# A change to a kernel

A Trainium2 kernel in raw Bass for eight cores. Each change is traced through the code before it is run; then its result is given, and at the end why.

## The inputs

The reference program's inputs, by name, type and shape, before any split over the cores:

~~~text
L0_attn_x: float32 [4, 1024, 256]
L0_attn_Wq: float32 [256, 256]
L0_attn_bq: float32 [256]
L0_attn_Wk: float32 [256, 256]
L0_attn_bk: float32 [256]
L0_attn_Wv: float32 [256, 256]
L0_attn_bv: float32 [256]
L0_attn_W1: float32 [256, 256]
L0_attn_b1: float32 [256]
L0_attn_W2: float32 [1024, 256]
L0_attn_b2: float32 [1024]
L0_attn_W3: float32 [256, 1024]
L0_attn_b3: float32 [256]
L0_ffn_Wq: float32 [256, 256]
L0_ffn_Wk: float32 [256, 256]
L0_ffn_Wv: float32 [256, 256]
L0_ffn_Wo: float32 [256, 256]
L0_ffn_g1: float32 [256]
L0_ffn_b1: float32 [256]
L0_ffn_g2: float32 [256]
L0_ffn_b2: float32 [256]
L0_ffn_Wg: float32 [256, 8]
L0_ffn_W1: float32 [8, 256, 128]
L0_ffn_W2: float32 [8, 128, 256]
~~~

## The kernel

This version passes the check below. Parts that the changes do not touch are left out, as marked.

~~~python
import math
from contextlib import ExitStack
import concourse.bass as bass
from concourse import mybir
ACT = mybir.ActivationFunctionType
ALU = mybir.AluOpType
AX = mybir.AxisListType
F32 = mybir.dt.float32
F32R = mybir.dt.float32r
BF16 = mybir.dt.bfloat16
U32 = mybir.dt.uint32
CORES = 8
P = 128
NB, S, D = 4, 1024, 256
HID = 1024
NH, DK = 16, 16
NE, EH = 8, 128
T = S // P
K = D // P
HALF = 512
C = S // HALF
TH = T // C
M2 = HID // P
LN_EPS = 1e-5
NORM_FLOOR = 1e-24
PARTS = 2
NPOS = 3
STACK = NPOS * DK
SHIFT_ROWS = 2
ROWS = 64
RING = 10
SLOTS = 4
VW = 32
QUARTER = HALF // 4
class LayerNorm:
    def __init__(self, sb, nc, name, mhalf, groups, once=None, twice=0):
# ... lines 37 to 43 left out
        self.stats_done = nc.alloc_semaphore(f"{name}_stats_done")
        self.moments_done = nc.alloc_semaphore(f"{name}_moments_done")
        self.spread_done = nc.alloc_semaphore(f"{name}_spread_done")
        self.rstd_ready = nc.alloc_semaphore(f"{name}_rstd_ready")
    def tile_stats(self, dve, t, src):
        dve.bn_stats(self.stats[:, t, :], src).then_inc(self.stats_done, 1)
    def moments(self, dve, g):
        some = self.groups[g]
        dve.wait_ge(self.stats_done, some.stop)
        for t in some:
            dve.bn_aggr(self.mean_var[:, t, :], self.stats[:, t, :]).then_inc(self.moments_done, 1)
        dve.wait_ge(self.moments_done, some.stop)
        tiles = slice(some.start, some.stop)
        for u in self.columns[g]:
            scale, add = ((1.0, LN_EPS), (1.0 + LN_EPS, LN_EPS * LN_EPS))[u]
            dve.tensor_scalar(self.spread[:, tiles, u], self.mean_var[:, tiles, 1], scale, add, ALU.mult, ALU.add)\
                .then_inc(self.spread_done, 1)
    def roots(self, pool, g):
        some, columns = self.groups[g], self.columns[g]
        tiles, factors = slice(some.start, some.stop), slice(columns[0], columns[-1] + 1)
        pool.wait_ge(self.spread_done, sum(len(c) for c in self.columns[:g + 1]))
        pool.tensor_tensor(self.rstd[:, tiles, factors], self.spread[:, tiles, factors],
                           self.mhalf[:, 0:len(some) * len(columns)].rearrange("p (t u) -> p t u", u=len(columns)),
                           ALU.pow).then_inc(self.rstd_ready, 1)
    def wait_roots(self, eng, g):
        eng.wait_ge(self.rstd_ready, g + 1)
    def normalise(self, dve, t, dst, src, factor=0):
        return dve.tensor_scalar(dst, src, self.mean_var[:, t, 0:1], self.rstd[:, t, factor:factor + 1],
                                 ALU.subtract, ALU.mult)
def three_products(pe, out, w, m, first, last):
    pe.matmul(out, w[0], m[0], start=first, stop=False)
    pe.matmul(out, w[0], m[1], start=False, stop=False)
    return pe.matmul(out, w[1], m[0], start=False, stop=last)
def build(nc, a, out):
    with ExitStack() as ctx:
        def sb(name, shape, dt=F32):
            return ctx.enter_context(nc.sbuf_tensor(name, shape, dt))
        size = {F32: 4, F32R: 4, BF16: 2}
        def region(*layers):
            held, buffers = [], []
            for layer in layers:
                held.append(sum(math.prod(shape[1:]) * size[dt] for _, shape, dt in layer))
            for layer in layers[:-1]:
                with ExitStack() as layer_ctx:
                    buffers += [layer_ctx.enter_context(nc.sbuf_tensor(*buffer)) for buffer in layer]
            buffers += [sb(*buffer) for buffer in layers[-1]]
            if held[-1] < max(held):
                sb(f"{layers[-1][0][0]}_room", [P, (max(held) - held[-1]) // 4])
            return buffers
        def weight_pair(name, shape):
            hi = sb(f"{name}_hi", shape, F32R)
            lo, raw = region([(f"{name}_lo", shape, F32R)], [(f"{name}_raw", shape, F32)])
            return (hi, lo), raw
        def flat(buffer):
            return buffer[:, :, :].rearrange("p a b -> p (a b)")
        def semaphore(name):
            return nc.alloc_semaphore(name)
        ident = sb("ident", [P, P])
# ... lines 102 to 152 left out
        negated = flat(squares)[0:SHIFT_ROWS * TH, 0:2 * P].bitcast(F32R).rearrange("r (u p) -> r u p", u=2)
# ... lines 154 to 158 left out
        banks = ctx.enter_context(nc.psum_tensor("banks", [P, 8, HALF], F32))
        X, Y = 0, 4
        maxima = sb("maxima", [P, 2, TH])
        shift_parts = sb("shift_parts", [P, 2, SHIFT_ROWS * TH], F32R)
# ... lines 163 to 177 left out
        loaded = {n: semaphore(f"{n}_loaded") for n in weights if n != "WqkT"}
        wqk_loaded = [semaphore(f"wqk_loaded{k}") for k in range(K)]
        turn = {n: i for i, n in enumerate(loaded)}
        first_hi_cut, first_cut = semaphore("wqk_hi_cut"), semaphore("wqk_cut")
        hi_cut, later_cut = (semaphore(f"weights_{n}") for n in ("hi_cut", "later_cut"))
        def load_weights(eng, n):
            eng.dma_start(weights[n][2][:, :, :], a[n].rearrange("(k p) n -> p k n", p=P))\
                .then_inc(loaded[n], 16)
        def cut_weights_hi(act, n):
            hi, lo, raw = weights[n]
            act.wait_ge(loaded[n], 16)
            act.activation(hi[:, :, :], raw[:, :, :], ACT.Copy).then_inc(hi_cut, 1)
        def cut_weights_lo(eng, n):
            hi, lo, raw = weights[n]
            eng.wait_ge(hi_cut, turn[n] + 1)
            eng.tensor_tensor(lo[:, :, :], raw[:, :, :], hi[:, :, :].bitcast(F32), ALU.subtract)\
                .then_inc(later_cut, 1)
        def wait_weights(pe, n):
            pe.wait_ge(later_cut, turn[n] + 1)
        ident_zeroed, ident_ready = semaphore("ident_zeroed"), semaphore("ident_ready")
        consts, ones_set = semaphore("consts_loaded"), semaphore("v_ones_set")
        rows_loaded, rows_spread, rows_copied = (semaphore(f"bias_rows_{n}") for n in ("loaded", "spread", "copied"))
# ... lines 200 to 207 left out
        x_loaded = [semaphore(f"x_loaded{g}") for g in range(PAIRS)]
        x_normed = semaphore("x_normed")
        xT_ready, xT_hi, xT_lo = (semaphore(f"xT_{n}") for n in ("ready", "hi", "lo"))
        qk_ready, qk_biased = semaphore("qk_ready"), semaphore("qk_biased")
        squared, floored, rnorm_ready = semaphore("squared"), semaphore("floored"), semaphore("rnorm_ready")
        q_scaled = semaphore("q_scaled")
        v_ready, v_hi, v_lo = semaphore("v_ready"), semaphore("v_hi"), semaphore("v_lo")
        fold_ready, fold_hi, fold_lo = semaphore("fold_ready"), semaphore("fold_hi"), semaphore("fold_lo")
        w1_rows_loaded, moved = semaphore("w1_rows_loaded"), semaphore("b1_moved_steps")
        qkT_ready, qkT_hi, qkT_lo = (semaphore(f"qkT_{n}") for n in ("ready", "hi", "lo"))
        tile_ready, f32_done = semaphore("tile_ready"), semaphore("f32_done")
        hi_done, lo_done = semaphore("hi_done"), semaphore("lo_done")
        o_ready, den_inverted, o_done = semaphore("o_ready"), semaphore("den_inverted"), semaphore("o_done")
        h3_ready, h3_biased, h3_normed = semaphore("h3_ready"), semaphore("h3_biased"), semaphore("h3_normed")
        x1_done = semaphore("x1_done")
        prepared, rows_zeroed = semaphore("buffers_prepared"), semaphore("last_rows_zeroed")
        wo_last_loaded, last_ready = semaphore("wo_last_loaded"), semaphore("last_heads_ready")
        wo_added, last_added = semaphore("wo_added"), semaphore("last_heads_added")
        last_scaled, last_part_added = semaphore("last_head_scaled"), semaphore("last_head_part_added")
        a_normed, z_done = semaphore("a_normed"), semaphore("z_done")
        unit_hi, rest_done, again_done = semaphore("unit_hi"), semaphore("rest_done"), semaphore("unit_again")
        unit_ready = semaphore("unit_ready")
        av_ready, av_copied, vh_ready = semaphore("av_ready"), semaphore("av_copied"), semaphore("vh_ready")
        q_loaded = [semaphore(f"q_loaded{n}") for n in range(SLOTS)]
        k_loaded = [semaphore(f"k_loaded{n}") for n in range(SLOTS)]
        shift_loaded = [semaphore(f"shift_loaded{n}") for n in range(SLOTS)]
        max_ready, max_read = semaphore("max_ready"), semaphore("max_read")
        shift_hi_done, shift_cut = semaphore("shift_hi_done"), semaphore("shift_cut")
        negated_done = semaphore("negated_done")
        st_ready, exp_done, pv_done = semaphore("st_ready"), semaphore("exp_done"), semaphore("pv_done")
        o_copied = semaphore("o_copied")
        inv_done = semaphore("inv_done")
        aoT_ready = semaphore("aoT_ready")
        aoT_hi, aoT_lo = semaphore("aoT_hi"), semaphore("aoT_lo")
        wo_ready, m_normed = semaphore("wo_ready"), semaphore("m_normed")
        xfT_ready, xf_done, xf_hi, xf_lo = (semaphore(f"xf_{n}") for n in ("ready", "done", "hi", "lo"))
        gate_ready, choose, gap_exp_done = semaphore("gate_ready"), semaphore("choose"), semaphore("gap_exp_done")
        up_ready, up_hi, up_lo = semaphore("up_ready"), semaphore("up_hi"), semaphore("up_lo")
        down_ready, y_summed, y_normed = semaphore("down_ready"), semaphore("y_summed"), semaphore("y_normed")
        part_scaled, part_added = semaphore("part_scaled"), semaphore("part_added")
        out_done, out_stored = semaphore("out_done"), semaphore("out_stored")
        CUT_P = [0, T]
        CUT_H1 = [2 * T, 2 * T + K + M2]
        CUT_H2 = [2 * T + K, 2 * T + 2 * K + M2]
        CUT_A = 2 * (T + K + M2)
        def bank_of(n):
            if n < 2 * T:
                return X + n % 4
            for c in range(C):
                if CUT_H1[c] <= n < CUT_H1[c] + K:
                    return Y + n - CUT_H1[c]
            return Y + (n - CUT_H2[0]) % 4 if n < CUT_H1[1] else X + (n - CUT_H2[1]) % 4
        AX_BANK = (X, Y + 2)
        UNITS = ((1, 0, 0, 2), (1, 1, 0, 3), (0, 0, 0, 0), (0, 1, 0, 1), (1, 0, 1, 2), (1, 1, 1, 3))
        EARLY_UNITS = 4
        AV_BANK = (4, 5, 0, 1)
        AGAIN_AT = (1, 2)
        def unit_block(n, at):
            which, m, c, _ = UNITS[n]
            return key_blocks[c][:, NPOS * m + at, :] if which else query_blocks[m][:, at, :]
        ST, ST_BANKS, PV = 4, 3, 7
        DIRECT = 2
        WO_BANK, LAST_BANK = 2, ((1, 6, 2, 0), (5, 3, 1, 6))
        GATE_BANK, UP_BANK, DOWN_BANK, FINAL_BANK = 6, (7, 0, 1), (2, 4), (7, 0, 1, 4)
        def last_out(n, t):
            return banks[:, LAST_BANK[n][t], 0:D]
        def max_bank_turns():
            yield from (("tile", 0, q) for q in range(TH))
            yield "maxima", 0
            yield from (("tile", 1, q) for q in range(TH))
            for j in range(NH - 2):
                yield "tile", j + 2, 0
                yield "maxima", j + 1
                yield "tile", j + 2, 1
                yield "tile", j + 2, 2
                if j > 0:
                    yield "head", j - 1
                yield "tile", j + 2, 3
            yield from (("maxima", NH - 1), ("head", NH - 3), ("head", NH - 2), ("head", NH - 1))
        TURNS = list(max_bank_turns())
        STEP = {turn: n + 1 for n, turn in enumerate(TURNS)}
        READ = {turn: n + 1 for n, turn in enumerate(t for t in TURNS if t[0] != "maxima")}
        LATE_BANK = {STEP["head", NH - 3]: 3, STEP["head", NH - 2]: 0, STEP["head", NH - 1]: 4}
        def max_bank(step):
            return LATE_BANK.get(step, 2 * ((step - 1) % 2))
        def wait_turn(eng, step):
            turn = TURNS[step - 1]
            if turn[0] == "maxima":
                eng.wait_ge(negated_done, turn[1] + 1)
            else:
                eng.wait_ge(max_read, READ[turn])
        def key_tile(s):
            return s // 2 + TH * (s % 2)
        def group_rows(g, many):
            return slice(ROWS * g, ROWS * g + many)
# ... lines 303 to 306 left out
        def _(sp):
            def load_keys(j, c):
                m, row, to = j // (NH // K), DK * (j % (NH // K)), ROWS * c
                sp.dma_start(k_stack[to:to + STACK, j % SLOTS, :].bitcast(F32),
                             key_blocks[c][row:row + DK, NPOS * m:NPOS * m + NPOS, :].bitcast(F32))\
                    .then_inc(k_loaded[j % SLOTS], 16)
            def load_queries(j):
                m, row = j // (NH // K), DK * (j % (NH // K))
                for g in range(2):
                    sp.dma_start(q_stack[ROWS * g:ROWS * g + STACK, j % SLOTS, :].bitcast(F32),
                                 query_blocks[m][row:row + DK, :, :].bitcast(F32)).then_inc(q_loaded[j % SLOTS], 16)
            def load_shift(j):
                sp.wait_ge(negated_done, j + 1)
                for g in range(2):
                    row = ROWS * g + STACK
                    sp.dma_start(q_stack[row:row + SHIFT_ROWS, j % SLOTS, :].bitcast(F32), negated[:, j % 2, :].bitcast(F32))\
                        .then_inc(shift_loaded[j % SLOTS], 16)
            def load_rows(g):
                two = slice(pairs[g].start, pairs[g].stop)
                sp.dma_start(x_in[:, two, :], xb[:, two, :]).then_inc(x_loaded[g], 16)
# ... lines 327 to 346 left out
            def wait_unit(n):
                sp.wait_ge(rest_done, n + 1)
                sp.wait_ge(again_done, n + 1)
# ... lines 350 to 382 left out
        def _(pool):
            pool.memset(mhalf[:, :], -0.5).then_inc(ident_zeroed, 1)
            pool.memset(ident[:, :], 0.0).then_inc(ident_zeroed, 1)
            pool.wait_ge(ident_zeroed, 2)
            pool.affine_select(out=ident[:, :], in_=ident[:, :], compare_op=ALU.not_equal, fill=1.0, base=0,
                               pattern=[[-1, P]], channel_multiplier=1).then_inc(ident_ready, 1)
            pool.memset(ones_line[:, :], 1.0).then_inc(ident_ready, 1)
# ... lines 390 to 421 left out
            cut_weights_lo(pool, "Uo")
            def cut_shift(j):
                parts = shift_parts[:, j % 2, :].rearrange("p (n t) -> p n t", n=SHIFT_ROWS)
                pool.wait_ge(max_read, READ["tile", j, TH - 1])
                if j >= 2:
                    pool.wait_ge(max_ready, STEP["maxima", j - 2])
                pool.tensor_copy(parts[:, 0, :], maxima[:, j % 2, :]).then_inc(shift_hi_done, 1)
                pool.wait_ge(shift_hi_done, j + 1)
                pool.tensor_tensor(parts[:, 1, :], maxima[:, j % 2, :], parts[:, 0, :].bitcast(F32), ALU.subtract)\
                    .then_inc(shift_cut, 1)
            def head_values(j):
                if j >= 2:
                    pool.wait_ge(pv_done, 4 * (j - 1))
                pool.tensor_copy(vh[:, j % 2, :, 0:DK], rows_v[:, :, DK * j:DK * j + DK]).then_inc(vh_ready, 1)
            pool.wait_ge(av_copied, T // 2)
            pool.wait_ge(prepared, 4)
            pool.memset(o_rows[:, :, D - DIRECT * DK:D], 0.0).then_inc(rows_zeroed, 1)
            for j in range(NH):
                cut_shift(j)
# ... lines 441 to 449 left out
            for e in range(NE - 1):
                pool.wait_ge(part_scaled, 2 * (e + 1))
                if e > 0:
                    pool.wait_ge(part_added, e)
                pool.tensor_tensor(y_rows[:, late, :], moe_part[:, e % 2, :, :], (y_rows if e else z)[:, late, :],
                                   ALU.add).then_inc(part_added, 1)
            for t in range(TH):
                ln_o.roots(pool, t)
        @block.scalar
        def _(act):
            def cut_hi(n, hi):
                act.wait_ge(f32_done, n + 1)
                act.activation(hi, f32[:, n % 2, :], ACT.Copy).then_inc(hi_done, 1)
            def make(n, bank, func, **kw):
                if n < CUT_A:
                    act.wait_ge(tile_ready, n + 1)
                if n >= 2:
                    act.wait_ge(lo_done, n - 1)
                act.activation(f32[:, n % 2, :], banks[:, bank, :], func, **kw).then_inc(f32_done, 1)
            def x_transposed_hi(c):
                for k in range(K):
                    act.wait_ge(xT_ready, K * c + k + 1)
                    act.activation(xT[0][:, k, HALF * c:HALF * c + HALF], banks[:, X + K * c + k, :], ACT.Copy)\
                        .then_inc(xT_hi, 1)
            def values_hi(n):
                act.wait_ge(v_ready, n + 1)
                act.activation(v[0][:, 2 * n:2 * n + 2, 0:D], banks[:, X + n, :].rearrange("p (u d) -> p u d", u=2),
                               ACT.Copy).then_inc(v_hi, 1)
            def qk_transposed_hi(tiles):
                for n in tiles:
                    which, c, k = 1 - n // (C * K), n // K % 2, n % K
                    act.wait_ge(qkT_ready, n + 1)
                    act.activation((qT, kT)[which][0][:, k, HALF * c:HALF * c + HALF], banks[:, Y + n % 4, :],
                                   ACT.Copy).then_inc(qkT_hi, 1)
            def scale_q(c):
                act.wait_ge(rnorm_ready, c + 1)
                for t in halves[c]:
                    act.activation(qk[:, t, 0:D], qk[:, t, 0:D], ACT.Copy, scale=rnorm[:, t, 0:1])\
                        .then_inc(q_scaled, 1)
            def probabilities(c, tiles):
                for kt in tiles:
                    n = CUT_P[c] + kt
                    make(n, bank_of(n), ACT.Exp, scale=rnorm[:, kt, 1:2])
                    cut_hi(n, wide[0][:, kt, :])
            def hidden_1(c):
                for m in range(K):
                    n = CUT_H1[c] + m
                    make(n, bank_of(n), ACT.Relu, bias=b1_moved[:, 1, m:m + 1])
                    cut_hi(n, h1T[0][:, m, :])
            def hidden_2(c):
                for m in range(M2):
                    n = CUT_H2[c] + m
                    make(n, bank_of(n), ACT.Relu, bias=b2_col[:, m:m + 1])
                    cut_hi(n, wide[0][:, m, :])
            act.dma_start(bias_line[:, :], a["bias_line"]).then_inc(rows_loaded, 16)
            act.wait_ge(rows_spread, 1)
            act.activation(bqk_row, banks[:, Y + 2, :], ACT.Copy).then_inc(rows_copied, 1)
            act.activation(bv_row, banks[:, Y + 3, 0:D], ACT.Copy).then_inc(rows_copied, 1)
            act.activation(b3_row[:, :], banks[:, Y + 3, D:2 * D], ACT.Copy).then_inc(rows_copied, 1)
            for k in range(K):
                act.wait_ge(wqk_loaded[k], 16)
                act.activation(wqk[0][:, k, :], wqk_raw[:, k, :], ACT.Copy).then_inc(first_hi_cut, 1)
            x_transposed_hi(0)
            cut_weights_hi(act, "Wv")
            cut_weights_hi(act, "W1T")
            x_transposed_hi(1)
            act.wait_ge(fold_ready, 1)
            act.activation(flat(wv[0]), banks[:, X, :], ACT.Copy).then_inc(fold_hi, 1)
            for t in range(T):
                act.wait_ge(qk_biased, t + 1)
# ... lines 520 to 546 left out
            def attention_input(c):
                for k in range(K):
                    n = CUT_A + K * c + k
                    act.wait_ge(tile_ready, n + 1)
                    make(n, AX_BANK[c] + k, ACT.Identity, bias=col["b1"][:, k:k + 1], scale=col["g1"][:, k:k + 1])
                    cut_hi(n, axT[0][:, k, HALF * c:HALF * c + HALF])
            def unit_first(n):
                which, m, c, bank = UNITS[n]
                act.wait_ge(unit_ready, n + 1)
                act.activation(unit_block(n, 0), banks[:, bank, :], ACT.Copy,
                               scale=1.0 if which else DK ** -0.5).then_inc(unit_hi, 1)
            def values_copied(n):
                act.wait_ge(av_ready, n + 1)
                act.activation(rows_v[:, 2 * n:2 * n + 2, :],
                               banks[:, AV_BANK[n], :].rearrange("p (u d) -> p u d", u=2), ACT.Copy)\
                    .then_inc(av_copied, 1)
            attention_input(0)
# ... lines 564 to 573 left out
            def exponential(j, s):
                n = T * j + s
                act.wait_ge(st_ready, n + 1)
                if n >= RING:
                    act.wait_ge(pv_done, (n - RING) // 2 + 1)
                act.activation(probs[:, n % RING, :], banks[:, ST + n % ST_BANKS, :], ACT.Exp).then_inc(exp_done, 1)
            def copy_shift(j):
                step = STEP["maxima", j]
                act.wait_ge(max_ready, step)
                if j >= 2:
                    act.wait_ge(shift_loaded[(j - 2) % SLOTS], 16 * 2 * ((j - 2) // SLOTS + 1))
                act.activation(negated[:, j % 2, :], banks[0:SHIFT_ROWS * TH, max_bank(step), 0:P], ACT.Copy,
                               scale=-1.0)\
                    .then_inc(negated_done, 1)
            def copy_o(j):
                act.wait_ge(pv_done, 4 * (j + 1))
                if j >= 2:
                    act.wait_ge(max_ready, STEP["head", j - 2])
                act.activation(o_out[:, j % 2, :], banks[:, PV, 0:QUARTER], ACT.Copy).then_inc(o_copied, 1)
            def attention_hi(k):
                act.wait_ge(aoT_ready, k + 1)
                act.activation(aoT[0][:, k, :], banks[:, k, :], ACT.Copy).then_inc(aoT_hi, 1)
            copy_shift(0)
            for j in range(NH):
                for kt in range(T):
                    exponential(j, kt)
                    if kt == 3 and j + 1 < NH:
                        copy_shift(j + 1)
                    if kt == 3 and j > 0:
                        copy_o(j - 1)
                    if (j, kt) in ((NH - 2, 4), (NH - 1, 1)):
                        attention_hi(j - (NH - 2))
            copy_o(NH - 1)
            act.wait_ge(max_read, READ["head", NH - 1])
            for t in (2, 3):
                act.wait_ge(last_ready, TH + t + 1)
                act.activation(moe_part[:, 0, t - 2, :], last_out(1, t), ACT.Copy, scale=inv_sum[:, 1, t:t + 1])\
                    .then_inc(last_scaled, 1)
            for k in range(K):
# ... lines 613 to 615 left out
            for k in range(K):
                act.wait_ge(xf_done, k + 1)
                act.activation(xfT[0][:, k, :], xf32[:, k, :], ACT.Copy).then_inc(xf_hi, 1)
            def expert_hi(e):
                act.wait_ge(up_ready, e + 1)
                act.activation(hidden[0][:, e, :], banks[:, UP_BANK[e % 3], :], ACT.Relu).then_inc(up_hi, 1)
            def expert_scaled(e):
                act.wait_ge(down_ready, 2 * (e + 1))
                if e >= 2:
                    act.wait_ge(part_added, e - 1)
                for u in range(2):
                    act.activation(moe_part[:, e % 2, u, :], banks[:, DOWN_BANK[e % 2] + 1, D * u:D * u + D], ACT.Copy,
                                   scale=cw[:, 2 + u, e:e + 1]).then_inc(part_scaled, 1)
            act.wait_ge(choose, 6)
# ... lines 630 to 638 left out
        def _(dve):
            def cut_lo(n, hi, lo):
                dve.wait_ge(hi_done, n + 1)
                dve.tensor_tensor(lo, f32[:, n % 2, :], hi.bitcast(F32), ALU.subtract).then_inc(lo_done, 1)
            def cut_many(first, tiles, dst):
                for m in tiles:
                    cut_lo(first + m, dst[0][:, m, :], dst[1][:, m, :])
            def attention_rows(c):
                for t in halves[c]:
                    bank = banks[:, (Y, X)[c] + t % 4, :]
                    dve.wait_ge(o_ready, t + 1)
                    dve.reciprocal(rden[:, t:t + 1], bank[:, D:D + 1]).then_inc(den_inverted, 1)
                    dve.wait_ge(den_inverted, t + 1)
                    dve.tensor_scalar(tok[:, t, :], bank[:, 0:D], rden[:, t:t + 1], None, ALU.mult)\
                        .then_inc(o_done, 1)
            def values_lo(n):
                two = slice(2 * n, 2 * n + 2)
                dve.wait_ge(v_hi, n + 1)
                dve.tensor_tensor(v[1][:, two, 0:D], banks[:, X + n, :].rearrange("p (u d) -> p u d", u=2), v[0][:, two, 0:D].bitcast(F32),
                                  ALU.subtract).then_inc(v_lo, 1)
            def floor_norms(c):
                half = slice(TH * c, TH * c + TH)
                dve.wait_ge(squared, 2 * TH * (c + 1))
                dve.tensor_scalar(ssq_floor[:, half, :], ssq[:, half, :], NORM_FLOOR, None, ALU.max)\
                    .then_inc(floored, 1)
            def qk_transposed_lo(n):
                which, c, k = 1 - n // (C * K), n // K % 2, n % K
                half = slice(HALF * c, HALF * c + HALF)
                dst = (qT, kT)[which]
                dve.wait_ge(qkT_hi, n + 1)
                dve.tensor_tensor(dst[1][:, k, half], banks[:, Y + n % 4, :], dst[0][:, k, half].bitcast(F32),
                                  ALU.subtract).then_inc(qkT_lo, 1)
            def mlp_rows(c, tiles):
                for t in tiles:
                    dve.wait_ge(h3_ready, t + 1)
                    dve.tensor_tensor(tok[:, t, :], banks[:, (X, Y)[c] + t % 4, 0:D], b3_row[:, :], ALU.add)\
                        .then_inc(h3_biased, 1)
                    dve.wait_ge(h3_biased, t + 1)
                    ln_out.tile_stats(dve, t, tok[:, t, :])
            def first_residual(g):
                ln_out.wait_roots(dve, g)
                for t in pairs[g]:
                    ln_out.normalise(dve, t, tok[:, t, :], tok[:, t, :]).then_inc(h3_normed, 1)
                for t in pairs[g]:
                    dve.wait_ge(h3_normed, t + 1)
                    dve.tensor_tensor(tok[:, t, :], tok[:, t, :], x_in[:, t, :], ALU.add).then_inc(x1_done, 1)
                for t in pairs[g]:
                    dve.wait_ge(x1_done, t + 1)
                    ln_z.tile_stats(dve, t, tok[:, t, :])
                ln_z.moments(dve, g)
            def attention_input(g):
                ln_z.wait_roots(dve, g)
                for t in pairs[g]:
                    ln_z.normalise(dve, t, a_rows[:, t, :], tok[:, t, :], 1).then_inc(a_normed, 1)
            def attention_input_lo(c):
                for k in range(K):
                    half = slice(HALF * c, HALF * c + HALF)
                    cut_lo(CUT_A + K * c + k, axT[0][:, k, half], axT[1][:, k, half])
            def unit_rest(n):
                which, m, c, bank = UNITS[n]
                dve.wait_ge(unit_hi, n + 1)
                dve.scalar_tensor_tensor(out=unit_block(n, 2 - which), in0=banks[:, bank, :],
                                         scalar=1.0 if which else DK ** -0.5, in1=unit_block(n, 0).bitcast(F32),
                                         op0=ALU.mult, op1=ALU.subtract).then_inc(rest_done, 1)
            def input_moments(g):
                dve.wait_ge(x_loaded[g], 16)
                for t in pairs[g]:
                    ln_in.tile_stats(dve, t, x_in[:, t, :])
                ln_in.moments(dve, g)
            def input_rows(g):
                ln_in.wait_roots(dve, g)
                for t in pairs[g]:
                    ln_in.normalise(dve, t, xn[:, t, :], x_in[:, t, :]).then_inc(x_normed, 1)
            def x_transposed_lo(c):
                half = slice(HALF * c, HALF * c + HALF)
                for k in range(K):
                    dve.wait_ge(xT_hi, K * c + k + 1)
                    dve.tensor_tensor(xT[1][:, k, half], banks[:, X + K * c + k, :], xT[0][:, k, half].bitcast(F32),
                                      ALU.subtract).then_inc(xT_lo, 1)
# ... lines 718 to 795 left out
            unit_rest(5)
            def tile_maximum(j, q):
                step = STEP["tile", j, q]
                dve.wait_ge(max_ready, step)
                if q == 0 and j >= 2:
                    dve.wait_ge(shift_cut, j - 1)
                dve.tensor_reduce(maxima[:, j % 2, q:q + 1], banks[:, max_bank(step):max_bank(step) + 2, :],
                                  AX.XY, ALU.max).then_inc(max_read, 1)
            def divide_head(j):
                step = STEP["head", j]
                turned = banks[:, max_bank(step), 0:P].rearrange("p (u r) -> p u r", u=TH)
                dve.wait_ge(max_ready, step)
                if j >= NH - DIRECT:
                    dve.reciprocal(inv_sum[:, j % 2, :], turned[:, :, DK]).then_inc(max_read, 1)
                    return
                dve.reciprocal(inv_sum[:, j % 2, :], turned[:, :, DK]).then_inc(inv_done, 1)
                dve.wait_ge(inv_done, j + 1)
                dve.tensor_tensor(o_rows[:, :, DK * j:DK * j + DK], turned[:, :, 0:DK],
                                  inv_sum[:, j % 2, :].unsqueeze(2).to_broadcast([P, TH, DK]), ALU.mult)\
                    .then_inc(max_read, 1)
            def attention_lo(k):
                dve.wait_ge(aoT_hi, k + 1)
                dve.tensor_tensor(aoT[1][:, k, :], banks[:, k, :], aoT[0][:, k, :].bitcast(F32), ALU.subtract)\
                    .then_inc(aoT_lo, 1)
            def add_wo(k, two):
                rows = z[:, 2 * two:2 * two + 2, :]
                dve.wait_ge(wo_ready, 2 * k + two + 1)
                if k > 0:
                    dve.wait_ge(wo_added, two + 1)
                dve.tensor_tensor(rows, banks[:, WO_BANK + two, :].rearrange("p (t d) -> p t d", t=2), rows, ALU.add)\
                    .then_inc(wo_added, 1)
            for q in range(TH):
                tile_maximum(0, q)
            for q in range(TH):
                tile_maximum(1, q)
            for j in range(NH - 2):
                tile_maximum(j + 2, 0)
                tile_maximum(j + 2, 1)
                tile_maximum(j + 2, 2)
                if j > 0:
                    divide_head(j - 1)
                tile_maximum(j + 2, 3)
            attention_lo(0)
            divide_head(NH - 3)
            dve.wait_ge(z_done, TH)
# ... lines 841 to 843 left out
            add_wo(1, 0)
            divide_head(NH - 2)
            def last_head_row(n, t):
                dve.wait_ge(max_read, READ["head", NH - DIRECT + n])
                dve.wait_ge(last_ready, TH * n + t + 1)
                dve.wait_ge(*((wo_added, K + t // 2 + 1), (last_added, t + 1))[n])
                dve.scalar_tensor_tensor(out=z[:, t, :], in0=last_out(n, t),
                                         scalar=inv_sum[:, n, t:t + 1], in1=z[:, t, :], op0=ALU.mult, op1=ALU.add)\
                    .then_inc(last_added, 1)
# ... lines 853 to 855 left out
            divide_head(NH - 1)
            for g, some in enumerate(own_pairs):
                for t in some:
                    if t < 2:
                        last_head_row(1, t)
                        dve.wait_ge(last_added, TH + t + 1)
                    else:
                        dve.wait_ge(last_part_added, 1)
                    ln_m.tile_stats(dve, t, z[:, t, :])
                ln_m.moments(dve, g)
            for g, some in enumerate(own_pairs):
                ln_m.wait_roots(dve, g)
                for t in some:
# ... lines 869 to 873 left out
            def after(step):
                dve.wait_ge(choose, step)
            def step(instruction):
                instruction.then_inc(choose, 1)
            def expert_lo(e):
                dve.wait_ge(up_hi, e + 1)
                dve.scalar_tensor_tensor(out=hidden[1][:, e, :], in0=banks[:, UP_BANK[e % 3], :], scalar=0.0,
                                         in1=hidden[0][:, e, :].bitcast(F32), op0=ALU.max, op1=ALU.subtract)\
                    .then_inc(up_lo, 1)
# ... lines 883 to 910 left out
            def expert_row(e, t, bank, column, ready):
                dve.wait_ge(down_ready, ready)
                if e > 0:
                    dve.wait_ge(y_summed, 2 * (e - 1) + min(t, 1) + 1)
                if t >= 2:
                    dve.wait_ge(part_added, e)
                dve.scalar_tensor_tensor(out=y_rows[:, t, :], in0=banks[:, bank, column:column + D],
                                         scalar=cw[:, t, e:e + 1], in1=(y_rows if e else z)[:, t, :],
                                         op0=ALU.mult, op1=ALU.add).then_inc(y_summed, 1)
# ... lines 920 to 926 left out
            def output_moments(t):
                expert_row(NE - 1, t, FINAL_BANK[t], 0, 2 * (NE - 1) + t + 1)
                dve.wait_ge(y_summed, 2 * (NE - 1) + t + 1)
                ln_o.tile_stats(dve, t, y_rows[:, t, :])
                ln_o.moments(dve, t)
            def output_rows(t):
                ln_o.wait_roots(dve, t)
                ln_o.normalise(dve, t, y_rows[:, t, :], y_rows[:, t, :]).then_inc(y_normed, 1)
                dve.wait_ge(y_normed, t + 1)
                dve.tensor_tensor(y_rows[:, t, :], y_rows[:, t, :], tok[:, t, :], ALU.add).then_inc(out_done, 1)
# ... lines 937 to 942 left out
        def _(pe):
            def values(n):
                for u in range(2):
                    t = 2 * n + u
                    pe.wait_ge(fold_lo, 1)
                    for k in range(K):
                        mm = three_products(pe, banks[:, X + n, D * u:D * u + D],
                                            [w[:, k, P * t:P * t + P] for w in xT], [m[:, k, :] for m in wv],
                                            k == 0, k == K - 1)
                mm.then_inc(v_ready, 1)
# ... lines 953 to 965 left out
            def fold_values():
                wait_weights(pe, "Wv")
                wait_weights(pe, "W1T")
                for m in range(K):
                    for k in range(K):
                        mm = three_products(pe, banks[:, X, D * m:D * m + D], [w[:, k, P * m:P * m + P] for w in wv],
                                            [o[:, k, :] for o in w1], k == 0, k == K - 1)
                mm.then_inc(fold_ready, 1)
# ... lines 974 to 1001 left out
            def transpose_o(c):
                pe.wait_ge(o_done, TH * (c + 1))
                for k in range(K):
                    if c == 1:
                        pe.wait_ge(f32_done, CUT_H2[0] + 4 + k + 1)
                    for q in range(TH):
                        mm = pe.transpose(banks[:, Y + k, P * q:P * q + P], tok[:, TH * c + q, P * k:P * k + P],
                                          ident[:, :])
                    mm.then_inc(tile_ready, 1)
# ... lines 1011 to 1039 left out
            WARM = (14, 2, 3, 8)
            pe.wait_ge(ident_ready, 1)
            def transpose_x(c, many):
                for q in range(TH):
                    t = TH * c + q
                    if q == 2:
                        keep_warm(Y, many)
                    pe.wait_ge(x_normed, t + 1)
                    for k in range(K):
                        mm = pe.transpose(banks[:, X + K * c + k, P * q:P * q + P], xn[:, t, P * k:P * k + P], ident[:, :])
                        if q == TH - 1:
                            mm.then_inc(xT_ready, 1)
            def keep_warm(bank, many):
                for _ in range(many):
                    pe.transpose(banks[:, bank, 0:P], ident[:, :], ident[:, :])
# ... lines 1055 to 1097 left out
            FILL_ROWS, FILL_LOADS, FILL_MAXIMA, FILL_TURN, FILL_TAIL = (8, 3), 8, 3, 5, (14, 3, 5)
            def fill(bank, many):
                for _ in range(many):
                    pe.matmul(banks[:, bank, :], uqk[0][:, 0, 0:P], uqk[0][:, 1, :], start=True, stop=True)
# ... lines 1102 to 1114 left out
            def project_unit(n):
                which, m, c, bank = UNITS[n]
                pe.wait_ge(lo_done, CUT_A + K * (c + 1))
                if n >= EARLY_UNITS:
                    pe.wait_ge(rest_done, n - EARLY_UNITS + 1)
                first = D * which + P * m
                for k in range(K):
                    mm = three_products(pe, banks[:, bank, :], [w[:, k, first:first + P] for w in uqk],
                                        [x[:, k, HALF * c:HALF * c + HALF] for x in axT], k == 0, k == K - 1)
                mm.then_inc(unit_ready, 1)
            def project_values(n):
                if AV_BANK[n] >= Y:
                    pe.wait_ge(h3_biased, TH + n + 1)
                else:
                    pe.wait_ge(rest_done, n + 1)
                for u in range(2):
# ... lines 1131 to 1150 left out
            def max_tile(j, q):
                step, slot = STEP["tile", j, q], j % SLOTS
                if q == 0:
                    pe.wait_ge(q_loaded[slot], 16 * 2 * (j // SLOTS + 1))
                    pe.wait_ge(k_loaded[slot], 16 * C * (j // SLOTS + 1))
                if step <= 2:
                    pe.wait_ge((av_copied, rest_done)[step - 1], (T // 2, len(UNITS))[step - 1])
                else:
                    wait_turn(pe, step - 2)
                for g in range(2):
                    rows = group_rows(g, STACK)
                    mm = pe.matmul(banks[:, max_bank(step) + g, :], q_stack[rows, slot, P * q:P * q + P],
                                   k_stack[rows, slot, :], start=True, stop=True)
                mm.then_inc(max_ready, 1)
            def transpose_maxima(j):
                step = STEP["maxima", j]
                wait_turn(pe, step - 2)
                pe.wait_ge(shift_cut, j + 1)
                pe.transpose(banks[0:SHIFT_ROWS * TH, max_bank(step), 0:P], shift_parts[:, j % 2, :].bitcast(F32), ident[:, :])\
                    .then_inc(max_ready, 1)
            def transposed_scores(j, s):
                n, slot, rows, column = T * j + s, j % SLOTS, group_rows(s % 2, STACK + SHIFT_ROWS), P * (s // 2)
                if s == 0:
                    pe.wait_ge(shift_loaded[slot], 16 * 2 * (j // SLOTS + 1))
                if n >= ST_BANKS:
                    pe.wait_ge(exp_done, n - ST_BANKS + 1)
                pe.matmul(banks[:, ST + n % ST_BANKS, :], k_stack[rows, slot, column:column + P], q_stack[rows, slot, :],
                          start=True, stop=True).then_inc(st_ready, 1)
            def weigh_values(j, s):
                pe.wait_ge(exp_done, T * j + s + 1)
                if s == 0:
                    pe.wait_ge(vh_ready, j + 1)
                    if j > 0:
                        pe.wait_ge(o_copied, j)
                for u in range(4):
                    mm = pe.matmul(banks[VW * u:VW * u + VW, PV, 0:QUARTER], vh[:, j % 2, key_tile(s), :],
                                   probs[:, (T * j + s) % RING, QUARTER * u:QUARTER * u + QUARTER],
                                   start=s == 0, stop=s == T - 1)
                if s % 2 == 1:
                    mm.then_inc(pv_done, 1)
            def transpose_head(j):
                step = STEP["head", j]
                pe.wait_ge(o_copied, j + 1)
                wait_turn(pe, step - 2)
                pe.transpose(banks[:, max_bank(step), 0:P], o_out[:, j % 2, :], ident[:, :]).then_inc(max_ready, 1)
            def last_head(n):
                pe.wait_ge(wo_last_loaded, 16 * TH)
                for u in range(TH):
                    if (n, u) == (0, 1):
                        pe.wait_ge(exp_done, NH * T - 2)
                    if (n, u) == (0, 2):
                        pe.wait_ge(wo_added, K + 1)
                    if (n, u) == (0, 3):
                        pe.wait_ge(max_read, READ["head", NH - DIRECT])
                    if n == 1 and u >= 2:
                        pe.wait_ge(last_added, u - 1)
                    pe.matmul(last_out(n, u), o_out[VW * u:VW * u + DK, n, :], wo_last[VW * u:VW * u + DK, n, 0:D],
                              start=True, stop=True).then_inc(last_ready, 1)
            def wo_rows(k, two):
                pe.wait_ge(aoT_lo, k + 1)
                if k > 0:
                    pe.wait_ge(wo_added, two + 1)
                for t in (2 * two, 2 * two + 1):
                    mm = three_products(pe, banks[:, WO_BANK + two, D * (t % 2):D * (t % 2) + D],
                                        [w[:, k, P * t:P * t + P] for w in aoT], [m[:, k, :] for m in uo],
                                        True, True)
                mm.then_inc(wo_ready, 1)
            def transpose_o_rows(k):
                for u in range(TH):
                    mm = pe.transpose(banks[:, k, P * u:P * u + P], o_rows[:, u, P * k:P * k + P], ident[:, :])
                mm.then_inc(aoT_ready, 1)
            fill(ST + 2, FILL_LOADS)
# ... lines 1223 to 1231 left out
            for j in range(NH):
                more = j + 2 < NH
                for i in range(T // 2):
                    transposed_scores(j, 2 * i)
                    transposed_scores(j, 2 * i + 1)
                    if i == 1 and j + 1 < NH:
                        transpose_maxima(j + 1)
                    if i == 3 and j > 0:
                        transpose_head(j - 1)
                    if more:
                        max_tile(j + 2, i)
                    for s in (2 * i - 4, 2 * i - 3):
                        if s >= 0:
                            weigh_values(j, s)
                        elif j > 0:
                            weigh_values(j - 1, T + s)
                    if (j, i) == (NH - 2, 2):
                        pe.wait_ge(negated_done, NH)
                        transpose_o_rows(0)
                    if (j, i) == (NH - 2, 3):
                        wait_weights(pe, "Uo")
                        wo_rows(0, 0)
                    if (j, i) == (NH - 1, 0):
                        pe.wait_ge(rows_zeroed, 1)
                        pe.wait_ge(max_read, READ["head", NH - 3])
                        transpose_o_rows(1)
                        wo_rows(0, 1)
                    if (j, i) == (NH - 1, 2):
# ... lines 1260 to 1268 left out
            last_head(1)
            fill(PV, FILL_TAIL[0])
            for q in range(TH):
                if q == 2:
                    fill(PV, FILL_TAIL[1])
                pe.wait_ge(m_normed, q + 1)
                for k in range(K):
                    mm = pe.transpose(banks[:, k, P * q:P * q + P], m_rows[:, q, P * k:P * k + P], ident[:, :])
                    if q == TH - 1:
                        mm.then_inc(xfT_ready, 1)
            fill(PV, FILL_TAIL[2])
            pe.wait_ge(xf_done, K)
            for t in range(TH):
# ... lines 1282 to 1285 left out
            def expert_up(e):
                if e >= 3:
                    pe.wait_ge(up_lo, e - 2)
                for k in range(K):
                    mm = three_products(pe, banks[:, UP_BANK[e % 3], :], [w[:, k, EH * e:EH * e + EH] for w in u1],
                                        [m[:, k, :] for m in xfT], k == 0, k == K - 1)
                mm.then_inc(up_ready, 1)
# ... lines 1293 to 1324 left out
def kernel(**inputs):
# ... lines 1326 to 1331 left out
    aps = {n: nc.dram_tensor(f"in_{n}", shape, F32, kind="ExternalInput").ap() for n, shape in shapes.items()}
    out = nc.dram_tensor("out", [HALF, D], F32, kind="ExternalOutput").ap()
    build(nc, aps, out)
    maps = []
    for core in range(CORES):
# ... lines 1337 to 1342 left out
~~~

## The check

Each version is built for the chip and then run in the instruction-level simulator with its race detector on. The run must end, and the outputs must be finite and agree with the reference within bounds. A version can fail by a data race, a semaphore race, a deadlock, NaN or inf, wrong values, a read of memory that it has not written, or a refusal by the build. The simulator fills memory that was never written with NaN and refuses most reads of bytes that still belong to an earlier tile. The race detector takes semaphore waits and drains, with what follows from them, as order. Queue order serves between TensorE's matmuls and transposes, except in the row-tile case below; on another engine it does not order a compute instruction's write after an earlier compute instruction's read, whatever the distance. It also counts as data races, when nothing orders them, two engines on one PSUM bank and 32-partition quadrant, reads included; two matmuls from different row tiles of one tiling mode into one bank and quadrant; and two Pool instructions in which different Q7 cores both read or both write the same 16 partitions, the cores being counted from each operand's start partition. A wait on an engine's compute instruction covers its earlier compute instructions. Most reads of SBUF or PSUM bytes last written under another tensor's name are refused, padding included.

## Change 1, to the kernel above

~~~diff
--- before.py
+++ after.py
@@ -233,7 +233,7 @@
         shift_loaded = [semaphore(f"shift_loaded{n}") for n in range(SLOTS)]
         max_ready, max_read = semaphore("max_ready"), semaphore("max_read")
         shift_hi_done, shift_cut = semaphore("shift_hi_done"), semaphore("shift_cut")
-        negated_done = semaphore("negated_done")
+        maxima_turned, negated_done = semaphore("maxima_turned"), semaphore("negated_done")
         st_ready, exp_done, pv_done = semaphore("st_ready"), semaphore("exp_done"), semaphore("pv_done")
         o_copied = semaphore("o_copied")
         inv_done = semaphore("inv_done")
@@ -272,30 +272,17 @@
         def last_out(n, t):
             return banks[:, LAST_BANK[n][t], 0:D]
         def max_bank_turns():
-            yield from (("tile", 0, q) for q in range(TH))
-            yield "maxima", 0
-            yield from (("tile", 1, q) for q in range(TH))
+            for j in range(2):
+                yield from (("tile", j, q) for q in range(TH))
             for j in range(NH - 2):
-                yield "tile", j + 2, 0
-                yield "maxima", j + 1
-                yield "tile", j + 2, 1
-                yield "tile", j + 2, 2
+                yield from (("tile", j + 2, q) for q in range(TH))
                 if j > 0:
                     yield "head", j - 1
-                yield "tile", j + 2, 3
-            yield from (("maxima", NH - 1), ("head", NH - 3), ("head", NH - 2), ("head", NH - 1))
-        TURNS = list(max_bank_turns())
-        STEP = {turn: n + 1 for n, turn in enumerate(TURNS)}
-        READ = {turn: n + 1 for n, turn in enumerate(t for t in TURNS if t[0] != "maxima")}
+            yield from (("head", j) for j in range(NH - 3, NH))
+        STEP = {turn: n + 1 for n, turn in enumerate(max_bank_turns())}
         LATE_BANK = {STEP["head", NH - 3]: 3, STEP["head", NH - 2]: 0, STEP["head", NH - 1]: 4}
         def max_bank(step):
             return LATE_BANK.get(step, 2 * ((step - 1) % 2))
-        def wait_turn(eng, step):
-            turn = TURNS[step - 1]
-            if turn[0] == "maxima":
-                eng.wait_ge(negated_done, turn[1] + 1)
-            else:
-                eng.wait_ge(max_read, READ[turn])
         def key_tile(s):
             return s // 2 + TH * (s % 2)
         def group_rows(g, many):
@@ -422,9 +409,9 @@
             cut_weights_lo(pool, "Uo")
             def cut_shift(j):
                 parts = shift_parts[:, j % 2, :].rearrange("p (n t) -> p n t", n=SHIFT_ROWS)
-                pool.wait_ge(max_read, READ["tile", j, TH - 1])
+                pool.wait_ge(max_read, STEP["tile", j, TH - 1])
                 if j >= 2:
-                    pool.wait_ge(max_ready, STEP["maxima", j - 2])
+                    pool.wait_ge(maxima_turned, j - 1)
                 pool.tensor_copy(parts[:, 0, :], maxima[:, j % 2, :]).then_inc(shift_hi_done, 1)
                 pool.wait_ge(shift_hi_done, j + 1)
                 pool.tensor_tensor(parts[:, 1, :], maxima[:, j % 2, :], parts[:, 0, :].bitcast(F32), ALU.subtract)\
@@ -578,11 +565,10 @@
                     act.wait_ge(pv_done, (n - RING) // 2 + 1)
                 act.activation(probs[:, n % RING, :], banks[:, ST + n % ST_BANKS, :], ACT.Exp).then_inc(exp_done, 1)
             def copy_shift(j):
-                step = STEP["maxima", j]
-                act.wait_ge(max_ready, step)
+                act.wait_ge(maxima_turned, j + 1)
                 if j >= 2:
                     act.wait_ge(shift_loaded[(j - 2) % SLOTS], 16 * 2 * ((j - 2) // SLOTS + 1))
-                act.activation(negated[:, j % 2, :], banks[0:SHIFT_ROWS * TH, max_bank(step), 0:P], ACT.Copy,
+                act.activation(negated[:, j % 2, :], banks[0:SHIFT_ROWS * TH, PV, QUARTER:QUARTER + P], ACT.Copy,
                                scale=-1.0)\
                     .then_inc(negated_done, 1)
             def copy_o(j):
@@ -604,7 +590,7 @@
                     if (j, kt) in ((NH - 2, 4), (NH - 1, 1)):
                         attention_hi(j - (NH - 2))
             copy_o(NH - 1)
-            act.wait_ge(max_read, READ["head", NH - 1])
+            act.wait_ge(max_read, STEP["head", NH - 1])
             for t in (2, 3):
                 act.wait_ge(last_ready, TH + t + 1)
                 act.activation(moe_part[:, 0, t - 2, :], last_out(1, t), ACT.Copy, scale=inv_sum[:, 1, t:t + 1])\
@@ -829,12 +815,10 @@
             for q in range(TH):
                 tile_maximum(1, q)
             for j in range(NH - 2):
-                tile_maximum(j + 2, 0)
-                tile_maximum(j + 2, 1)
-                tile_maximum(j + 2, 2)
+                for q in range(TH):
+                    tile_maximum(j + 2, q)
                 if j > 0:
                     divide_head(j - 1)
-                tile_maximum(j + 2, 3)
             attention_lo(0)
             divide_head(NH - 3)
             dve.wait_ge(z_done, TH)
@@ -844,7 +828,7 @@
             add_wo(1, 0)
             divide_head(NH - 2)
             def last_head_row(n, t):
-                dve.wait_ge(max_read, READ["head", NH - DIRECT + n])
+                dve.wait_ge(max_read, STEP["head", NH - DIRECT + n])
                 dve.wait_ge(last_ready, TH * n + t + 1)
                 dve.wait_ge(*((wo_added, K + t // 2 + 1), (last_added, t + 1))[n])
                 dve.scalar_tensor_tensor(out=z[:, t, :], in0=last_out(n, t),
@@ -1156,18 +1140,16 @@
                 if step <= 2:
                     pe.wait_ge((av_copied, rest_done)[step - 1], (T // 2, len(UNITS))[step - 1])
                 else:
-                    wait_turn(pe, step - 2)
+                    pe.wait_ge(max_read, step - 2)
                 for g in range(2):
                     rows = group_rows(g, STACK)
                     mm = pe.matmul(banks[:, max_bank(step) + g, :], q_stack[rows, slot, P * q:P * q + P],
                                    k_stack[rows, slot, :], start=True, stop=True)
                 mm.then_inc(max_ready, 1)
             def transpose_maxima(j):
-                step = STEP["maxima", j]
-                wait_turn(pe, step - 2)
                 pe.wait_ge(shift_cut, j + 1)
-                pe.transpose(banks[0:SHIFT_ROWS * TH, max_bank(step), 0:P], shift_parts[:, j % 2, :].bitcast(F32), ident[:, :])\
-                    .then_inc(max_ready, 1)
+                pe.transpose(banks[0:SHIFT_ROWS * TH, PV, QUARTER:QUARTER + P], shift_parts[:, j % 2, :].bitcast(F32),
+                             ident[:, :]).then_inc(maxima_turned, 1)
             def transposed_scores(j, s):
                 n, slot, rows, column = T * j + s, j % SLOTS, group_rows(s % 2, STACK + SHIFT_ROWS), P * (s // 2)
                 if s == 0:
@@ -1180,6 +1162,7 @@
                 pe.wait_ge(exp_done, T * j + s + 1)
                 if s == 0:
                     pe.wait_ge(vh_ready, j + 1)
+                    pe.wait_ge(negated_done, min(j + 2, NH))
                     if j > 0:
                         pe.wait_ge(o_copied, j)
                 for u in range(4):
@@ -1191,7 +1174,7 @@
             def transpose_head(j):
                 step = STEP["head", j]
                 pe.wait_ge(o_copied, j + 1)
-                wait_turn(pe, step - 2)
+                pe.wait_ge(max_read, step - 2)
                 pe.transpose(banks[:, max_bank(step), 0:P], o_out[:, j % 2, :], ident[:, :]).then_inc(max_ready, 1)
             def last_head(n):
                 pe.wait_ge(wo_last_loaded, 16 * TH)
@@ -1201,7 +1184,7 @@
                     if (n, u) == (0, 2):
                         pe.wait_ge(wo_added, K + 1)
                     if (n, u) == (0, 3):
-                        pe.wait_ge(max_read, READ["head", NH - DIRECT])
+                        pe.wait_ge(max_read, STEP["head", NH - DIRECT])
                     if n == 1 and u >= 2:
                         pe.wait_ge(last_added, u - 1)
                     pe.matmul(last_out(n, u), o_out[VW * u:VW * u + DK, n, :], wo_last[VW * u:VW * u + DK, n, 0:D],
@@ -1234,10 +1217,6 @@
                 for i in range(T // 2):
                     transposed_scores(j, 2 * i)
                     transposed_scores(j, 2 * i + 1)
-                    if i == 1 and j + 1 < NH:
-                        transpose_maxima(j + 1)
-                    if i == 3 and j > 0:
-                        transpose_head(j - 1)
                     if more:
                         max_tile(j + 2, i)
                     for s in (2 * i - 4, 2 * i - 3):
@@ -1245,15 +1224,19 @@
                             weigh_values(j, s)
                         elif j > 0:
                             weigh_values(j - 1, T + s)
+                    if i == 1 and j + 1 < NH:
+                        transpose_maxima(j + 1)
+                    if i == 3 and j > 0:
+                        transpose_head(j - 1)
                     if (j, i) == (NH - 2, 2):
-                        pe.wait_ge(negated_done, NH)
+                        pe.wait_ge(max_read, STEP["head", NH - 4])
                         transpose_o_rows(0)
                     if (j, i) == (NH - 2, 3):
                         wait_weights(pe, "Uo")
                         wo_rows(0, 0)
                     if (j, i) == (NH - 1, 0):
                         pe.wait_ge(rows_zeroed, 1)
-                        pe.wait_ge(max_read, READ["head", NH - 3])
+                        pe.wait_ge(max_read, STEP["head", NH - 3])
                         transpose_o_rows(1)
                         wo_rows(0, 1)
                     if (j, i) == (NH - 1, 2):
~~~

### Trace

1. The diff, in order.
- A new semaphore `maxima_turned`.
- `max_bank_turns` loses its "maxima" turns, and "head" moves after the fourth tile. `TURNS`, `READ` and `wait_turn` go, and `STEP` now numbers both `max_ready` and `max_read`.
- Pool `cut_shift`: waits on `max_read` and on `maxima_turned`, `j - 1`.
- ACT `copy_shift`: waits on `maxima_turned` and reads bank PV=7, columns 128:256, partitions 0-7. The tail wait is renumbered.
- DVE: four tiles, then `divide_head(j - 1)`; `last_head_row` is renumbered.
- PE: `max_tile` and `transpose_head` wait for `max_read` at `step - 2`. `transpose_maxima` writes bank 7 and has no turn wait. `weigh_values` at s=0 gains `negated_done`. Both transposes move behind the tile and the weighing, and the (14,2), (15,0) and (0,3) waits are altered.

2. Numbering. Heads 0 and 1 take tile steps 1-8 and head 2 takes 9-12 (j=0 gives no head turn). Then come tiles 3 at 13-16, head 0 at 17, tiles 4 at 18-21 and head 1 at 22. At the end, tile (15,3) is 76 and heads 12, 13, 14, 15 are 77, 78, 79, 80.
PE at (j,i) issues `max_tile(j + 2, i)`, and at i=3 `transpose_head(j - 1)` after it. For j=1 that is tiles 3, then head 0, as numbered. DVE reads in the same order, four tiles and then `divide_head(j - 1)`. Only PE increments `max_ready` and only DVE increments `max_read`, once per turn: both early-return and normal paths of `divide_head` add one. The counts agree.

3. Does `step - 2` protect the alternating banks? Step 18 uses banks 2-3 and waits for 16, which used 2-3; step 17 (head 0) uses bank 0 and waits for 15. Late banks: head 13 (78) goes to bank 3 after read 76, the last tile there. Head 14 (79) goes to bank 0 after read 77 (head 12, bank 0). Bank 0 also held aoT k=0; its readers are ACT `attention_hi(0)` and DVE `attention_lo(0)`, and `wo_rows(0, 0)` at (14,3) already waited for `aoT_lo` 1 on PE. Head 15 goes to bank 4 after read 78, the same event that it waited for before.

4. `transpose_o_rows(0)` at (14,2) writes bank 0. Head 12, step 77, was transposed into `2 * (76 % 2)` = 0 at (13,3). The added `pe.wait_ge(max_read, STEP["head", NH - 4])` waits for 77, so the read is over. The removed `negated_done` ≥ 16 is repeated by `weigh_values(14, 0)` just above. Bank 2 for `wo_rows(0, 0)` was last read at 76, and bank 3 for `wo_rows(0, 1)` at 78, which (15,0) waits for.

5. Can the maxima transpose break an open PV accumulation? It clears written bits on bank 7, quadrant 0. At (j,1) the weighing loop gives s = -2, -1, that is `weigh_values(j - 1, 6)` and `(j - 1, 7)`, the second with `stop`. The transpose follows both. The next PV matmul is `weigh_values(j, 0)` at (j,2) with `start=True`. TensorE matmuls complete in program order by the Trainium skill's tensor engine page, so it never falls inside a group.

6. Can PE and ACT meet in bank 7? These pairs need order.
- The transpose for j+1 against `copy_o(j - 1)`, made eligible by the same finished group. ACT at kt=3 runs `copy_shift(j + 1)` first, which waits for `maxima_turned` ≥ j+2, so the transpose has completed before `copy_o(j - 1)` can be reached.
- That transpose against `copy_o(j - 2)`: `weigh_values(j - 1, 0)` waited for `o_copied` ≥ j-1.
- `copy_shift(j + 1)` and `copy_o(j - 1)` against the following matmuls: `weigh_values(j, 0)` waits for `negated_done` ≥ j+2 and `o_copied` ≥ j.
For j=15 there is no transpose, and min gives 16.

7. First trips. At (0,1) no weighing has run, so what orders `transpose_maxima(1)` after ACT's `copy_shift(0)` read of the same columns? `transposed_scores(0, 0)` waits for `shift_loaded[0]` ≥ 32; those DMAs were issued after SP's `negated_done` ≥ 1. That chain closes it. For j=1, `weigh_values(0, 0)` at (0,2) had waited for `negated_done` ≥ 2.
Before all of this, bank 7 was read by DVE in `mlp_rows` for t=7. `transpose_maxima(0)` waits for `shift_cut` 1, which needs `max_read` 4, and those DVE reductions come after that row; a wait covers the engine's earlier work.

8. Deadlock at (j,1)-(j,2)? `transpose_maxima(j + 1)` needs `cut_shift(j + 1)`, whose tiles were issued in the previous j (head 1's before the loop) and whose `maxima_turned` ≥ j is already met. ACT reaches `copy_shift(j + 1)` after exponential (j,3), whose scores PE issued before the transpose. Its `shift_loaded` wait is for head j-1, already needed by that head's scores. PE at (j,2) needs `exp_done` 8j+3 for its scores, then `negated_done` j+2, which ACT supplies without needing any later PE work. With j=0: `weigh_values(0, 0)` needs `negated_done` 2, from `maxima_turned` 2, issued at (0,1). With j=14: `negated_done` 16 from `copy_shift(15)`. `transpose_head(j - 1)` at (j,3) needs `o_copied` j, already passed at (j,2). `max_read` 77 at (14,2) needs only the transpose of (13,3). No cycle.

9. Buffers reused on one engine. `inv_sum[:, j % 2]` is rewritten by `divide_head(j)` after head j-2's multiply; DVE queue order would not count. Its `max_ready` wait leads to PE's `max_read` ≥ step-2: head 14 gets 77, exactly head 12; head 15 gets 78, exactly head 13; earlier heads have a margin of three. `shift_parts` for j waits for `maxima_turned` ≥ j-1, the transpose of j-2. `maxima` keeps `shift_cut`, and `negated` keeps `shift_loaded`. `o_out` waits for `max_ready` at the new `STEP["head", j - 2]`, which PE increments for that head.

10. Operands. Output [8, 128] fp32 at bank 7, byte 512 of the bank, partition 0, stays in one bank; ACT may read PSUM. PV matmuls use all 128 rows, as does the transpose, so no row tiles mix. `last_head` (0,3) to bank 0 waits for 79, the head 14 read. ACT's tail waits for 80.

11. Left out: the prologue between `fill(ST + 2, FILL_LOADS)` and the head loop, with `transpose_maxima(0)` and any further fills, and SP's loading loop. A fill into PV behind that transpose would matter, but no printed line shows one.

12. Weighing. No printed access lacks order. The riskiest new one is PE's maxima transpose in bank 7 beside ACT's reads; `copy_shift` ahead of `copy_o` with its `maxima_turned` wait, and `negated_done` in `weigh_values`, close it. The forecast is a pass, with the unseen prologue as the remaining risk.

Verdict before the run: it passes the check (chance of passing: 87 in 100).

### Result

The version passed the check. It also gave the right result on a Trainium2 chip.

## Why change 1 passed

A near version failed with a data race:

~~~text
PsumBankConflict: PSUM bank conflict (core 0): PE WRITE(banks) and the earlier DVE READ(banks) both use PSUM bank 0, partitions 0-31, and nothing orders them: the earlier instruction is DVE instruction #286 and engine PE is only synchronized with DVE instructions through #284.
Prior Instruction I-1861 : DVE TensorTensor wait:S[inv_done]>=13 out=[dt.float32@o_rows_set+192:[[1024, 128], [256, 4], [1, 16]]] in=[dt.float32@banks_set:[[4096, 128], [32, 4], [1, 16]], dt.float32@inv_sum_set:[[8, 128], [1, 4], [0, 16]]] op=AluOpType.mult  update:S[max_read]++1
[cut]
~~~

From that version to this one:

~~~diff
--- before.py
+++ after.py
@@ -1230,5 +1230,5 @@
                         transpose_head(j - 1)
                     if (j, i) == (NH - 2, 2):
-                        pe.wait_ge(max_read, STEP["tile", NH - 1, TH - 1])
+                        pe.wait_ge(max_read, STEP["head", NH - 4])
                         transpose_o_rows(0)
                     if (j, i) == (NH - 2, 3):
~~~

The tightest place is bank 0 at (14,2), where `transpose_o_rows(0)` overwrites it. The new numbering gives tile (15,3) turn 76 and head 12 turn 77. Since `2 * (76 % 2)` = 0, `divide_head(12)` reads bank 0. It now follows all four maxima on DVE, so a count of 76 no longer covers it. `pe.wait_ge(max_read, STEP["head", NH - 4])` asks for 77, which its final multiply raises.

The near version waited for `STEP["tile", NH - 1, TH - 1]`, 76. Its message names the head 12 multiply (`inv_done` >= 13, source at bank 0, `update:S[max_read]++1`) as DVE #286, with PE synchronized only through #284. That fits one wait short: the tile's reduction, then the reciprocal, then the multiply. The rule, from the check and the Trainium skill's PSUM page, is that two engines on one bank and quadrant need an order, and a wait covers only instructions up to the one counted.

In the earlier kernel `divide_head(j - 1)` ran before the fourth `tile_maximum`. There `pe.wait_ge(negated_done, NH)`, which depends on tile (15,3) being read, covered the division too.

The maxima transpose in bank 7 is held by `copy_shift` ahead of `copy_o`, and by the `negated_done` and `o_copied` waits in `weigh_values`.

The trace in hindsight. The forecast was right. Step 4 decided it: head 12 in bank 0, turn 77, closed by the new wait, the very spot of the near version's race. Steps 5 and 6 closed bank 7.

Step 9 is false in "earlier heads have a margin of three": head 13 waits for 76 against head 11 at 72, a margin of four, and heads 2 to 12 have eight.

Step 7 is incomplete: after `mlp_rows` the last printed reader of bank 7 is ACT's `attention_input(1)`, through `AX_BANK[1] + 1`. `project_unit` orders it by waiting for `lo_done` at `CUT_A + K * (c + 1)`.

Step 11 rested on left-out lines of the prologue and of SP; the pass settles that doubt for the simulated program.

To carry over. When a read is moved later in an engine's order and the turns of a shared counter are renumbered, recount each wait before that bank's reuse: together with the waits already passed, it must cover the last read of the bank, here head 12 at 77 and not the last tile at 76.
